# A change to a kernel

A Trainium2 kernel in raw Bass. Each change is traced through the code before it is run; then its result is given, and at the end why.

## The inputs

From the reference program:

~~~python
kernel_name = 'mk_decoder_postln_d1_seqx_r2_e0f250'
~~~

The reference program's inputs, by name, type and shape:

~~~text
x: float32 [8, 512, 512]
ctx_1024: float32 [8, 512, 512]
L0_attn_decay_logit: float32 [512]
L0_attn_W: float32 [512, 512]
L0_attn_b: float32 [512]
L0_attn_conv_w: float32 [512, 1, 5]
L0_attn_conv_b: float32 [512]
L0_xattn_igate_w: float32 [8, 1536]
L0_xattn_igate_b: float32 [8]
L0_xattn_fgate_w: float32 [8, 1536]
L0_xattn_fgate_b: float32 [8]
L0_xattn_ln_scale: float32 [512]
L0_ffn_r1_w: float32 [256, 518]
L0_ffn_r1_b: float32 [256]
L0_ffn_r2_w: float32 [32, 256]
L0_ffn_w_up: float32 [32, 2048, 512]
L0_ffn_w_down: float32 [32, 512, 1024]
L0_ffn_a_up: float32 [16, 256, 512]
L0_ffn_a_down: float32 [16, 512, 128]
~~~

## The kernel

This version passes the check below. Parts that the changes do not touch are left out, as marked.

~~~python
from contextlib import ExitStack
import concourse.bass as bass
from concourse import mybir
F32 = mybir.dt.float32
BF16 = mybir.dt.bfloat16
I32 = mybir.dt.int32
U32 = mybir.dt.uint32
ALU = mybir.AluOpType
ACT = mybir.ActivationFunctionType
AX = mybir.AxisListType
P = 128
NB, T, D = 8, 512, 512
C = D // P
TB = T // P
NT = NB * TB
TAPS, PAD = 5, 2
NH, DH = 8, 64
NE, NG = 32, 16
RH = D // 2
RM = RH // P
INTER, AINT = 1024, 128
J = INTER // P
CAP = int(1.25 * NB * T / NE)
CAP2 = CAP - P
NTOK = NB * T
NSTAT = 6
GATE = 40
VW = DH + 1
PVN = 96
LN_EPS, CELL_EPS, SPARSE, A_SCALE = 1e-5, 1e-6, 1e-6, 0.05
AFTER = [512, 896, 1152]
AFTERW = [384, 256, 128]
SCW = 1280
MAXBIT = 29
class Batch:
    def __init__(self, t, off):
        self.t, self.off, self.slot = t, off, off % 2
    def __add__(self, k):
        return Batch(self.t, self.off + k)
    def __sub__(self, k):
        return Batch(self.t, self.off - k)
    def line(self, per, k=0):
        fixed = self.off * per + k
        return fixed if isinstance(self.t, int) else self.t * per + fixed
    def landed(self, dmas=1):
        fixed = 16 * dmas * (self.off // 2 + 1)
        return fixed if isinstance(self.t, int) else self.t * (8 * dmas) + fixed
class Steps:
    def __init__(self, sem, names, lead=0):
        self.sem, self.names, self.lead, self.next = sem, names, lead, 0
        self.index = {n: i for i, n in enumerate(names)}
    def __call__(self, name):
        assert self.names[self.next] == name, (name, self.names[self.next])
        self.next = (self.next + 1) % len(self.names)
        return self.sem
    def at(self, name, b):
        per = len(self.names)
        return self.sem, b.line(per, self.lead * per + self.index[name] + 1)
    def start(self, eng):
        if self.lead:
            eng.sem_inc(self.sem, self.lead * len(self.names))
class Room:
    def __init__(self, arena, size, used=0):
        self.arena, self.size, self.used = arena, size, used
# ... lines 65 to 79 left out
def run_pipeline(eng, step):
    full = dict(a=True, s=True, r=True, x1=True, x2=True)
    step(Batch(0, 0), **full | dict(s=False, r=False))
    step(Batch(0, 1), **full | dict(r=False))
    with eng.Fori(0, (NB - 4) // 2) as i:
        t = i * 2
        for p in range(2):
            step(Batch(t, 2 + p), **full)
    step(Batch(0, NB - 2), **full | dict(x2=False))
    step(Batch(0, NB - 1), **full | dict(x1=False, x2=False))
    step(Batch(0, NB), **full | dict(a=False, x1=False, x2=False))
    step(Batch(0, NB + 1), **full | dict(a=False, s=False, x1=False, x2=False))
def run_experts(eng, expert):
    expert(Batch(0, 0), True, False)
    expert(Batch(0, 1), False, False)
    with eng.Fori(0, (NE - 4) // 2) as i:
        t = i * 2
        for p in range(2):
            expert(Batch(t, 2 + p), False, False)
    expert(Batch(0, NE - 2), False, False)
    expert(Batch(0, NE - 1), False, True)
def decoder_kernel(nc, xT_d, kT_d, v_d, decay_d, WT_d, b_d, cw_d, cb_d, wi_d, wf_d, ib_d, fb_d, ln_d,
                   r1x_d, r1s_d, r1b_d, r2_d, wup_d, wdn_d, aup_d, adn_d, out_d):
    x2_d = nc.dram_tensor("x2_rows", (NTOK + CAP, D), F32, kind="Internal").ap()
    acc_d = nc.dram_tensor("acc_rows", (NTOK + CAP, D), F32, kind="Internal").ap()
    ctx = ExitStack()
    with ctx:
        def sem(name):
            return ctx.enter_context(nc.semaphore(name))
        every = {e: [] for e in ("tensor", "vector", "scalar", "pool")}
        def steps(name, names, lead=3):
            p = Steps(sem(name), names, lead)
            every[name.split("_")[-1]].append(p)
            return p
        held = sem("held")
        def hold(eng):
            eng.sem_inc(held, 1)
        def start(eng, name):
            for p in every[name]:
                p.start(eng)
        ROOM = 51520
        arena = ctx.enter_context(nc.sbuf_tensor("arena", [P, ROOM], F32))
        keep_t = ctx.enter_context(nc.sbuf_tensor("keep", [P, 1684], F32))
        bank = [ctx.enter_context(nc.psum_tensor(f"bank{i}", [P, 512], F32)) for i in range(8)]
# ... lines 124 to 141 left out
        WT = room.take(C, D)
# ... lines 143 to 157 left out
        ST = room.take(C, T)
# ... lines 159 to 164 left out
        ND = 3
        Dm = [room.take(SCW) for _ in range(ND)]
        x2 = [room.take(TB, D) for _ in range(2)]
        x2T = room.take(C, T)
        hg = room.take(RM, T)
# ... lines 170 to 196 left out
        mvr = room.take(TB, 2)
        vr = room.take(2, TB)
        st6 = room.take(TB, NSTAT)
        junk = zeros.bitcast(BF16).rearrange("p (a d) -> p a d", a=TB)
        zeros = zeros[:, 0:D]
        lg = room.take(TB, NE)
        nmx = room.take(TB)
        pr = room.take(TB, NE)
        top8 = room.take(TB, 8)
        at8 = room.take(TB, 8, dt=U32)
        ex2 = room.take(TB, 2)
        oh0 = room.take(TB, NE)
        oh1 = room.take(TB, NE)
        wsum = room.take(TB)
        Wb = bank[0:2]
        Tb = bank[2]
        Sb = bank[3:5]
        Bb = bank[5]
        Pb = bank[6:8]
        ld_c = sem("ld_consts")
        ld_x = sem("ld_x")
        ld_k = sem("ld_k")
        ld_z = [sem(f"ld_kz{i}") for i in range(2)]
        ld_v = [sem(f"ld_v{i}") for i in range(2)]
        st_x2 = sem("st_x2")
        st_acc = sem("st_acc")
        st_dum = sem("st_dummy_rows")
        cs_v = steps("const_vector", ["zero", "misc", "dec1", "dec2", "gkv", "tap"], 0)
        cs_a = steps("const_scalar", ["dec"], 0)
        cs_p = steps("const_pool", ["ident0", "ident"] + [f"sel{q}" for q in range(4)] + ["iota"], 0)
        re_a = steps("ret_scalar", [x for c in range(C) for x in (f"u{c}", f"cv{c}")])
        re_v = steps("ret_vector", [x for c in range(C) for x in
                                    [f"scan{c}"] + [f"tap{k}_{c}" for k in range(TAPS - 1)]])
        re_t = steps("ret_tensor", [f"w{tb}" for tb in range(TB)])
        n1_a = steps("ln1_scalar", [f"raw{tb}" for tb in range(TB)])
        n1_v = steps("ln1_vector", [f"bn{tb}" for tb in range(TB)] + ["aggr"] + [f"out{tb}" for tb in range(TB)])
        n1_p = steps("ln1_pool", ["eps", "rstd"])
        qt_t = steps("qT_tensor", [f"t{tb}" for tb in range(TB)])
        qt_a = steps("qT_scalar", [f"q{tb}" for tb in range(TB)])
        ga_t = steps("gate_tensor", ["gates", "cols"])
        ga_a = steps("gate_scalar", ["ig", "fx", "exp", "log", "hi", "m0", "mid", "gcol", "ng", "en"])
        ga_v = steps("gate_vector", ["abs", "min", "logf", "cum", "g", "max", "neg", "r1", "lo"])
        bc_t = steps("max_tensor", [f"bc{h}" for h in range(NH)])
        at_t = steps("att_tensor", [f"s{h}_{i}" for h in range(NH) for i in range(3)])
        pv_t = steps("pv_tensor", [f"pv{h}" for h in range(NH)])
        at_a = steps("att_scalar", [x for h in range(NH) for x in (f"relu{h}", f"exp{h}")])
        at_p = steps("att_pool", [f"mask{h}" for h in range(NH)])
        at_v = steps("att_vector", [f"mul{h}_{i}" for h in range(NH) for i in range(3)])
        ev_v = steps("ev_vector", [x for h in range(NH) for x in (f"neg{h}", f"den{h}", f"eps{h}", f"rec{h}", f"out{h}")])
        l2_v = steps("ln2_vector", ["bn2", "aggr2", "scaled", "sum", "bn3", "aggr3"] +
# ... lines 247 to 254 left out
        b0 = Batch(0, 0)
        bl = Batch(0, NB - 1)
        xc = xT[:, :, PAD:PAD + T]
        room2 = Room(arena, ROOM)
# ... lines 259 to 278 left out
        emp = room2.take(2 * NE)
        off = room2.take(1)
        slot = room2.take(2, NT)
        shi = room2.take(2, NT)
# ... lines 283 to 301 left out
        Yb = bank[6:8]
        ld_wu = [sem(f"ld_wup{i}") for i in range(2)]
        ld_wd = [sem(f"ld_wdown{i}") for i in range(2)]
        ld_au = [sem(f"ld_aup{i}") for i in range(2)]
        ld_ad = [sem(f"ld_adown{i}") for i in range(2)]
        ld_g = [sem(f"gathered{i}") for i in range(2)]
        st_y = sem("scattered")
        NSEL = MAXBIT + 1
        se_v = steps("sel_vector", ["scT0", "scT1", "lo", "thr"] +
                     [x for i in range(NSEL) for x in (f"cmp{i}", f"bit{i}", f"lo{i}", f"thr{i}")] +
                     ["gt", "need", "off", "eqthr", "eq", "eqscan", "eqoff", "eqok", "eqsel", "sel", "scan",
                      "selbase", "masked", "posT0", "posT1", "oh0", "pr0", "s0", "oh1", "pr1", "s1",
                      "hi", "lo_", "hi2"], 0)
        se_p = steps("sel_pool", ["blk0", "blk1", "low1", "blk2", "blk3", "low2", "blk4", "blk5", "low3", "blk6",
                                  "blk7", "iotas"], 0)
        se_t = steps("sel_tensor", ["scT0", "scT1"] + [f"cnt{i}" for i in range(NSEL)] +
                     ["gtc", "eqo", "selo", "posT0", "posT1"], 0)
        li_v = steps("list_vector", [f"w{i}" for i in range(2 * NT)], 0)
        li_t = steps("list_tensor", [f"m{i}" for i in range(2 * NT)], 0)
        lf_v = steps("listfin_vector", ["tid", "w", "empty", "fill", "idx"], 0)
        up_t = steps("up_tensor", [f"up{j}" for j in range(J + 1)], 2)
        up_a = steps("up_scalar", [f"silu{j}" for j in range(J + 1)], 2)
        up_v = steps("up_vector", [f"mul{j}" for j in range(J + 1)], 2)
        xr_t = steps("rowsin_tensor", ["x0", "x1"], 2)
        xr_a = steps("rowsin_scalar", ["x0", "x1"], 2)
        dn_t = steps("down_tensor", ["d0", "d1"], 2)
        dn_a = steps("down_scalar", ["d0", "d1"], 2)
        yr_t = steps("rowsout_tensor", ["y0", "y1"], 2)
        yr_v = steps("rowsout_vector", ["y0", "y1"], 2)
        ig_p = steps("gatherindex_pool", ["copy"])
        is_p = steps("scatterindex_pool", ["copy"])
        ld_f = [sem(f"ld_fin{i}") for i in range(2)]
        st_f = [sem(f"st_fin{i}") for i in range(2)]
        fi_v = steps("fin_vector", ["bn", "aggr", "out"], 2)
        fi_p = steps("fin_pool", ["eps", "rstd"], 2)
        NCONST = 18
        block = ctx.enter_context(nc.Block())
        @block.sync
        def _(sp):
            sp.wait_ge(*cs_v.at("misc", b0))
            for dst, src in ((WT, WT_d), (wgq[:, :, 0:NH], wi_d[:, 0:C]), (wgk[:, :, 0:NH], wi_d[:, C:2 * C]),
                             (wgv[:, :, 0:NH], wi_d[:, 2 * C:]), (wgq[:, :, 32:GATE], wf_d[:, 0:C]),
                             (wgk[:, :, 32:GATE], wf_d[:, C:2 * C]), (wgv[:, :, 32:GATE], wf_d[:, 2 * C:]),
                             (gbias[0:NH], ib_d), (gbias[32:GATE], fb_d), (a_dec, decay_d), (cw, cw_d),
                             (cb, cb_d), (rb, b_d), (lns, ln_d.to_broadcast([P, D])), (r1x, r1x_d),
                             (r1s[0:NSTAT], r1s_d), (r1b, r1b_d), (r2, r2_d)):
                sp.dma_start(dst, src).then_inc(ld_c, 16)
            def load_x(b):
                sp.wait_ge(*re_v.at(f"tap{TAPS - 2}_{C - 1}", b - 1))
                sp.dma_start(xc, xT_d[b.line(1)]).then_inc(ld_x, 16)
            def load_context(b):
                sp.wait_ge(*ga_t.at("gates", b - 1))
                sp.dma_start(kT, kT_d[b.line(1)]).then_inc(ld_k, 16)
                sp.wait_ge(*pv_t.at(f"pv{NH - 1}", b - 2))
                for r in range(2):
                    half = slice(r * DH, (r + 1) * DH)
                    sp.dma_start(kz[b.slot][half, r], kT_d[b.line(1), half]).then_inc(ld_z[b.slot], 16)
                for tb in range(TB):
                    dst = va[b.slot][:, tb, 0:NH * VW].rearrange("p (h w) -> p h w", h=NH)[:, :, 0:DH]
                    sp.dma_start(dst, v_d[b.line(1), :, tb]).then_inc(ld_v[b.slot], 16)
            def store_x2(b):
                sp.wait_ge(*l2_v.at(f"out{TB - 1}", b))
                for rows, done in ((x2_d, st_x2), (acc_d, st_acc)):
                    dst = rows[0:NTOK].rearrange("(n a p) d -> n p a d", a=TB, p=P)[b.line(1)]
                    sp.dma_start(dst, x2[b.slot]).then_inc(done, 16)
            def step(n, a, s, r, x1, x2):
                if r:
                    store_x2(n - 2)
                if a:
                    load_context(n)
                if x2:
                    load_x(n + 2)
            load_x(b0)
            for rows in (x2_d, acc_d):
                sp.dma_start(rows[NTOK:NTOK + P], zeros).then_inc(st_dum, 16)
                sp.dma_start(rows[NTOK + P:], zeros[0:CAP2]).then_inc(st_dum, 16)
            load_x(b0 + 1)
            run_pipeline(sp, step)
            sp.wait_ge(*ro_v.at("save", bl))
            sp.wait_ge(*ro_t.at("lg", bl))
            sp.wait_ge(st_x2, 16 * NB)
            sp.wait_ge(st_acc, 16 * NB)
            def load_expert(e, pair):
                s = e.slot
                sp.wait_ge(*up_t.at(f"up{J - 1}", e - 2))
                sp.dma_start(wu[s], wup_d[e.line(1)]).then_inc(ld_wu[s], 16)
                sp.wait_ge(*up_t.at(f"up{J}", e - 2))
                sp.dma_start(au[s], aup_d[pair]).then_inc(ld_au[s], 16)
                sp.wait_ge(*dn_t.at("d1", e - 2))
                sp.dma_start(wd[s], wdn_d[e.line(1)]).then_inc(ld_wd[s], 16)
                sp.dma_start(ad[s], adn_d[pair]).then_inc(ld_ad[s], 16)
            for p in range(2):
                load_expert(Batch(0, p), 0)
            with sp.Fori(0, NE // 2 - 1) as i:
                t, pair = i * 2, i + 1
                for p in range(2):
                    load_expert(Batch(t, 2 + p), pair)
            def load_fin(b):
                src = acc_d[0:NTOK].rearrange("(n a p) d -> n p a d", a=TB, p=P)[b.line(1)]
                sp.dma_start(fin[b.slot], src).then_inc(ld_f[b.slot], 16)
            def store_fin(b):
                sp.wait_ge(*fi_v.at("out", b))
                dst = out_d[b.line(1)].rearrange("(a p) d -> p a d", p=P)
                sp.dma_start(dst, fin[b.slot]).then_inc(st_f[b.slot], 16)
            sp.wait_ge(st_y, 32 * NE)
            load_fin(Batch(0, 0))
            load_fin(Batch(0, 1))
            with sp.Fori(0, (NB - 2) // 2) as i:
                t = i * 2
                for p in range(2):
                    b = Batch(t, p)
                    store_fin(b)
                    sp.wait_ge(st_f[p], b.landed())
                    load_fin(b + 2)
            for p in range(2):
                store_fin(Batch(0, NB - 2 + p))
            for p in range(2):
                sp.wait_ge(st_f[p], Batch(0, NB - 2 + p).landed())
        @block.tensor
        def _(pe):
# ... lines 422 to 425 left out
            def broadcast_max(b, h):
                if h == 0:
                    pe.wait_ge(*ga_v.at("lo", b))
                    pe.wait_ge(*ga_a.at("mid", b))
                    pe.wait_ge(*at_a.at(f"exp{NH - 1}", b - 1))
                else:
                    pe.wait_ge(*at_a.at(f"exp{h - 1}", b))
                pe.matmul(Bb[:, :], sel[:, h, :], bfs[b.slot], start=True, stop=True).then_inc(bc_t(f"bc{h}"), 1)
# ... lines 434 to 447 left out
            def queries(b):
                for tb in range(TB):
                    w = Wb[tb % 2]
                    pe.wait_ge(*n1_v.at(f"out{tb}", b))
                    if tb >= 2:
                        pe.wait_ge(*qt_a.at(f"q{tb - 2}", b))
                    else:
                        pe.wait_ge(*ro_a.at(f"x{tb + 2}", b - 2))
                    for c in range(C):
                        m = pe.transpose(w[:, c * P:(c + 1) * P], x1[b.slot][:, tb, c * P:(c + 1) * P], ident)
                    m.then_inc(qt_t(f"t{tb}"), 1)
            def gates(b):
                pe.wait_ge(*qt_a.at(f"q{TB - 1}", b))
                pe.wait_ge(ld_k, b.line(16, 16))
                pe.wait_ge(*ga_a.at("gcol", b - 1))
                for c in range(C):
                    pe.matmul(Tb[0:GATE, :], wgq[:, c, :], qT[b.slot][:, c, :], start=(c == 0), stop=False)
                for c in range(C):
                    m = pe.matmul(Tb[0:GATE, :], wgk[:, c, :], kT[:, c, :], start=False, stop=(c == C - 1))
                m.then_inc(ga_t("gates"), 1)
            def gate_columns(b):
                pe.wait_ge(*ga_v.at("neg", b))
                pe.wait_ge(*ro_a.at("lg", b - 2))
                hold(pe)
                for tb in range(TB):
                    m = pe.transpose(Tb[:, tb * GATE:(tb + 1) * GATE], gm[0:GATE, tb * P:(tb + 1) * P],
                                     ident[0:GATE, 0:GATE])
                m.then_inc(ga_t("cols"), 1)
            def scores(b, h, chunks):
                if (h, chunks[0]) == (0, 0):
                    pe.wait_ge(ld_z[b.slot], b.landed(2))
                own = [(tb * P, P, tb, tb) for tb in range(TB)]
                rest = [(AFTER[tb] - AFTER[min(tb, 1)], AFTERW[tb], tb, tb + 1) for tb in range(TB - 1)]
# ... lines 481 to 491 left out
            def values(b, h):
                if h == 0:
                    pe.wait_ge(ld_v[b.slot], b.landed(TB))
                pe.wait_ge(*at_v.at(f"mul{h}_2", b))
                if h >= 2:
# ... lines 497 to 505 left out
            def router_in(b, before):
                for tb in range(TB):
# ... lines 508 to 516 left out
                    for c in range(C):
                        m = pe.transpose(w[:, c * P:(c + 1) * P], x2[b.slot][:, tb, c * P:(c + 1) * P], ident)
                    m.then_inc(ro_t(f"x{tb}"), 1)
            def router_stats(b, before):
                pe.wait_ge(*ro_v.at("stats", b))
                if before:
                    pe.wait_ge(*ga_a.at("fx", b + 2))
                else:
                    pe.wait_ge(*ga_a.at("gcol", bl))
                    pe.wait_ge(*ro_a.at("lg", b - 1))
                for tb in range(TB):
                    m = pe.transpose(Tb[0:NSTAT, tb * P:(tb + 1) * P], st6[:, tb, :], ident)
                m.then_inc(ro_t("st"), 1)
            def router_hidden(b, k, before):
                pe.wait_ge(*ro_a.at(f"x{TB - 1}", b))
                if before:
                    pe.wait_ge(*qt_a.at(f"q{k + 2}", b + 2))
                for c in range(C):
                    pe.matmul(Wb[k][:, :], r1x[:, c, k * P:(k + 1) * P], x2T[:, c, :], start=(c == 0), stop=False)
                pe.wait_ge(*ro_a.at("st", b))
                pe.matmul(Wb[k][:, :], r1s[:, k * P:(k + 1) * P], stT, start=False, stop=True)\
                    .then_inc(ro_t(f"h{k}"), 1)
            def router_logits(b):
                pe.wait_ge(*ro_a.at("h1", b))
                for tb in range(TB):
                    for k in range(RM):
                        m = pe.matmul(Tb[:, tb * NE:(tb + 1) * NE], hg[:, k, tb * P:(tb + 1) * P], r2[:, k, :],
                                      start=(k == 0), stop=(k == RM - 1))
                m.then_inc(ro_t("lg"), 1)
            def step(n, a, s, r, x1, x2):
                if s:
                    scores(n - 1, 0, (0, 1))
                for h in range(NH):
                    if s:
                        if h + 2 < NH:
                            broadcast_max(n - 1, h + 2)
                        scores(n - 1, h, (2,))
                        if h + 1 < NH:
                            scores(n - 1, h + 1, (0, 1))
                    if a:
                        if h in (1, 2):
                            retention(n, 2 * h - 2)
                            retention(n, 2 * h - 1)
                        if h == 4:
                            queries(n)
                            gates(n)
                    if r:
                        if h == 3:
                            router_in(n - 2, a)
                        if h == 5:
                            router_stats(n - 2, a)
                        if h in (5, 6):
                            router_hidden(n - 2, h - 5, a)
                        if h == 7:
                            router_logits(n - 2)
                    if a and h == 7:
                        gate_columns(n)
                    if s:
                        values(n - 1, h)
                if a:
                    broadcast_max(n, 0)
                    broadcast_max(n, 1)
# ... lines 579 to 602 left out
            def rows_in(e):
                pe.wait_ge(ld_g[e.slot], e.landed(2))
                for k in range(2):
                    pe.wait_ge(*xr_a.at(f"x{k}", e - 1))
                    for c in range(2):
                        ch = slice((2 * k + c) * P, (2 * k + c + 1) * P)
                        pe.transpose(Xb[k][:, c * CAP:c * CAP + P], xg[e.slot][:, 0, ch], ident)
                        m = pe.transpose(Xb[k][:, c * CAP + P:(c + 1) * CAP], xg[e.slot][0:CAP2, 1, ch],
                                         ident[0:CAP2, 0:CAP2])
                    m.then_inc(xr_t(f"x{k}"), 1)
            def up(e, j):
                if j == 0:
                    pe.wait_ge(ld_wu[e.slot], e.landed())
                    pe.wait_ge(*xr_a.at("x1", e))
                if j == J:
                    pe.wait_ge(ld_au[e.slot], e.landed())
                if j < 2:
                    pe.wait_ge(*up_v.at(f"mul{J - 1 + j}", e - 1))
# ... lines 621 to 629 left out
            def down(e):
                pe.wait_ge(ld_wd[e.slot], e.landed())
                pe.wait_ge(ld_ad[e.slot], e.landed())
                pe.wait_ge(*up_v.at(f"mul{J}", e))
                for k in range(2):
                    pe.wait_ge(*dn_a.at(f"d{k}", e - 1))
                    for c in range(2):
                        ch = slice((2 * k + c) * P, (2 * k + c + 1) * P)
                        for j in range(J + 1):
                            w = wd[e.slot][:, j, ch] if j < J else ad[e.slot][:, ch]
                            m = pe.matmul(Db[k][:, c * CAP:(c + 1) * CAP], w, hact[:, j, :], start=(j == 0), stop=(j == J))
                    m.then_inc(dn_t(f"d{k}"), 1)
            def rows_out(e):
                pe.wait_ge(*dn_a.at("d1", e))
                for k in range(2):
                    pe.wait_ge(*yr_v.at(f"y{k}", e - 1))
                    for c in range(C):
                        if k == 0:
                            m = pe.transpose(Yb[0][:, c * P:(c + 1) * P], yT[:, c, 0:P], ident)
                        else:
                            m = pe.transpose(Yb[1][0:CAP2, c * P:(c + 1) * P], yT[:, c, P:CAP], ident)
                    m.then_inc(yr_t(f"y{k}"), 1)
            def expert(e, first, last_):
                up(e, 0)
                if not first:
                    rows_out(e - 1)
                for j in range(1, J + 1):
                    up(e, j)
                if not last_:
                    rows_in(e + 1)
                down(e)
# ... lines 661 to 664 left out
        def _(act):
# ... lines 666 to 669 left out
            def inputs(b, c):
                if c == 0:
                    act.wait_ge(ld_x, b.line(16, 16))
                    act.wait_ge(*re_t.at(f"w{TB - 1}", b - 1))
                act.activation(ST[:, c, :], xc[:, c, :], ACT.Identity, scale=a_one[:, c:c + 1])\
                    .then_inc(re_a(f"u{c}"), 1)
                act.activation(cv[:, c, :], xc[:, c, :], ACT.Identity, scale=cw[:, c, PAD:PAD + 1],
                               bias=cb[:, c:c + 1]).then_inc(re_a(f"cv{c}"), 1)
            def raw_rows(b, tb):
                if tb == 0:
                    act.wait_ge(*l2_v.at("sum", b - 2))
                    act.wait_ge(*qt_t.at(f"t{TB - 1}", b - 2))
                act.wait_ge(*re_t.at(f"w{tb}", b))
                act.activation(x1[b.slot][:, tb, :], Wb[tb % 2][:, :], ACT.Copy).then_inc(n1_a(f"raw{tb}"), 1)
            def queries(b):
                act.wait_ge(*at_t.at(f"s{NH - 1}_2", b - 2))
                for tb in range(TB):
                    act.wait_ge(*qt_t.at(f"t{tb}", b))
                    act.activation(qT[b.slot][:, :, tb * P:(tb + 1) * P],
                                   Wb[tb % 2][:, :].rearrange("p (c t) -> p c t", c=C), ACT.Copy)\
                        .then_inc(qt_a(f"q{tb}"), 1)
            def gates_1(b):
                act.wait_ge(*ga_v.at("lo", b - 1))
                act.wait_ge(*ga_t.at("gates", b))
                act.activation(g_ig[0:NH], Tb[0:NH, :], ACT.Identity, bias=gbias[0:NH]).then_inc(ga_a("ig"), 1)
                act.activation(g_fx[0:NH], Tb[32:GATE, :], ACT.Identity, bias=gbias[32:GATE]).then_inc(ga_a("fx"), 1)
            def gates_2(b):
                act.wait_ge(*ga_v.at("abs", b))
                act.activation(g_ab[0:NH], g_ab[0:NH], ACT.Exp, scale=-1.0).then_inc(ga_a("exp"), 1)
                act.wait_ge(*ga_a.at("exp", b))
                act.activation(g_l[0:NH], g_ab[0:NH], ACT.Ln, bias=1.0).then_inc(ga_a("log"), 1)
            def gates_3(b):
                act.wait_ge(*ga_v.at("max", b))
                act.wait_ge(*bc_t.at(f"bc{NH - 1}", b - 2))
                act.activation(bfs[b.slot][0:NH], g_m[0:NH], ACT.Copy, scale=-1.0).then_inc(ga_a("hi"), 1)
                act.wait_ge(*ga_v.at("r1", b))
                act.activation(g_m0[0:NH], g_r[0:NH], ACT.Copy).then_inc(ga_a("m0"), 1)
                act.activation(bfs[b.slot][32:GATE], g_r[0:NH], ACT.Copy).then_inc(ga_a("mid"), 1)
            def gates_4(b):
                act.wait_ge(*ga_t.at("cols", b))
                act.wait_ge(*ev_v.at(f"den{NH - 1}", b - 2))
                act.wait_ge(*at_a.at(f"exp{NH - 1}", b - 2))
                act.activation(gcol[b.slot], Tb[:, 0:TB * GATE].rearrange("p (a g) -> p a g", a=TB), ACT.Copy)\
                    .then_inc(ga_a("gcol"), 1)
                act.wait_ge(*ga_a.at("gcol", b))
                act.activation(ng[b.slot], gcol[b.slot][:, :, 0:NH], ACT.Copy, scale=-1.0).then_inc(ga_a("ng"), 1)
                act.activation(en[b.slot], gcol[b.slot][:, :, 32:GATE], ACT.Exp).then_inc(ga_a("en"), 1)
# ... lines 717 to 735 left out
            def router_1(b):
                act.wait_ge(*ro_t.at("h1", b - 1))
                for tb in range(TB):
                    act.wait_ge(*ro_t.at(f"x{tb}", b))
                    act.activation(x2T[:, :, tb * P:(tb + 1) * P],
                                   Wb[tb % 2][:, :].rearrange("p (c t) -> p c t", c=C), ACT.Copy)\
                        .then_inc(ro_a(f"x{tb}"), 1)
            def router_stats(b):
                act.wait_ge(*ro_t.at("st", b))
                act.activation(stT[0:NSTAT], Tb[0:NSTAT, :], ACT.Copy).then_inc(ro_a("st"), 1)
            def router_2(b, k):
                act.wait_ge(*ro_t.at("lg", b - 1))
                act.wait_ge(*ro_t.at(f"h{k}", b))
                act.activation(hg[:, k, :], Wb[k][:, :], ACT.Gelu, bias=r1b[:, k:k + 1]).then_inc(ro_a(f"h{k}"), 1)
            def router_3(b):
                act.wait_ge(*ro_t.at("lg", b))
                act.wait_ge(*ro_v.at("lsub", b - 1))
                act.activation(lg, Tb[:, 0:TB * NE].rearrange("p (a e) -> p a e", a=TB), ACT.Copy)\
                    .then_inc(ro_a("lg"), 1)
            def router_4(b):
                act.wait_ge(*ro_v.at("lsub", b))
                act.activation(pr, pr, ACT.Exp).then_inc(ro_a("exp"), 1)
            def step(n, a, s, r, x1, x2):
                for h in range(NH):
                    if s and h + 2 < NH:
                        decays(n - 1, h + 2)
                    if a and h in (1, 2):
                        raw_rows(n, 2 * h - 2)
                        raw_rows(n, 2 * h - 1)
                    if r and h == 3:
                        router_1(n - 2)
                    if a and h == 4:
                        queries(n)
                        gates_1(n)
                    if r and h == 5:
                        router_stats(n - 2)
                    if a:
                        if h == 5:
                            gates_2(n)
                        if h == 6:
                            gates_3(n)
                    if r and h in (5, 6):
                        router_2(n - 2, h - 5)
                    if h >= NH - C and x1:
                        inputs(n + 1, h - (NH - C))
                    if r and h == 7:
                        router_3(n - 2)
                if r:
                    router_4(n - 2)
                if a:
                    gates_4(n)
                    decays(n, 0)
                    decays(n, 1)
# ... lines 789 to 791 left out
            def rows_in(e):
                act.wait_ge(*up_t.at(f"up{J}", e - 1))
                for k in range(2):
                    act.wait_ge(*xr_t.at(f"x{k}", e))
                    act.activation(xeT[:, 2 * k:2 * k + 2, :],
                                   Xb[k][:, 0:2 * CAP].rearrange("p (c t) -> p c t", c=2), ACT.Copy)\
                        .then_inc(xr_a(f"x{k}"), 1)
# ... lines 799 to 818 left out
        def _(dve):
# ... lines 820 to 843 left out
            def retained(b, c):
                dve.wait_ge(*re_a.at(f"u{c}", b))
                dve.tensor_tensor_scan(ST[:, c, :], a_dec[:, c:c + 1].to_broadcast([P, T]), ST[:, c, :], 0.0,
                                       ALU.mult, ALU.add).then_inc(re_v(f"scan{c}"), 1)
                dve.wait_ge(*re_a.at(f"cv{c}", b))
                for i, k in enumerate(k for k in range(TAPS) if k != PAD):
                    if i:
                        dve.wait_ge(*re_v.at(f"tap{i - 1}_{c}", b))
                    dve.scalar_tensor_tensor(cv[:, c, :], xT[:, c, k:k + T], cw[:, c, k:k + 1], cv[:, c, :],
                                             ALU.mult, ALU.add).then_inc(re_v(f"tap{i}_{c}"), 1)
            def norm1_stats(b, tb):
                if tb == 0:
                    dve.wait_ge(*n1_v.at(f"out{TB - 1}", b - 1))
                dve.wait_ge(*n1_a.at(f"raw{tb}", b))
                dve.bn_stats(bn1[:, tb, :], x1[b.slot][:, tb, :]).then_inc(n1_v(f"bn{tb}"), 1)
            def norm1(b):
                dve.wait_ge(*n1_v.at(f"bn{TB - 1}", b))
                hold(dve)
                for tb in range(TB):
                    m = dve.bn_aggr(mv1[:, tb, :], bn1[:, tb, :])
                m.then_inc(n1_v("aggr"), 1)
            def norm1_out(b):
                dve.wait_ge(*n1_p.at("rstd", b))
                for tb in range(TB):
                    dve.tensor_scalar(x1[b.slot][:, tb, :], x1[b.slot][:, tb, :], mv1[:, tb, 0:1], rs1[:, tb:tb + 1],
                                      ALU.subtract, ALU.mult).then_inc(n1_v(f"out{tb}"), 1)
            def weigh(b, h):
                dve.wait_ge(*at_p.at(f"mask{h}", b))
                for i, (at, n) in enumerate(((0, 512), (512, 384), (896, 384))):
                    dve.wait_ge(*at_t.at(f"s{h}_{i}", b))
                    d = Dm[h % ND][:, at:at + n]
                    dve.scalar_tensor_tensor(d, Sb[(3 * h + i) % 2][:, 0:n], DH ** -0.5, d, ALU.mult, ALU.mult)\
                        .then_inc(at_v(f"mul{h}_{i}"), 1)
            def head_out(b, h):
                pv = Pb[h % 2][:, 0:TB * PVN].rearrange("p (a w) -> p a w", a=TB)
                dve.wait_ge(*pv_t.at(f"pv{h}", b))
                if h == 0:
                    dve.wait_ge(*ga_a.at("en", b))
                    dve.wait_ge(*ro_t.at(f"x{TB - 1}", b - 2))
                    dve.wait_ge(*ro_v.at("stats", b - 2))
                    if b.off >= 2:
                        dve.wait_ge(st_x2, b.line(16, -16))
                        dve.wait_ge(st_acc, b.line(16, -16))
                if h:
                    dve.wait_ge(*ev_v.at(f"out{h - 1}", b))
                else:
                    dve.wait_ge(*ev_v.at(f"out{NH - 1}", b - 1))
                dve.scalar_tensor_tensor(den, pv[:, :, DH], -1.0, en[b.slot][:, :, h], ALU.mult, ALU.max)\
                    .then_inc(ev_v(f"neg{h}"), 1)
                dve.wait_ge(*ev_v.at(f"neg{h}", b))
                dve.tensor_tensor(den, pv[:, :, DH], den, ALU.max).then_inc(ev_v(f"den{h}"), 1)
                dve.wait_ge(*ev_v.at(f"den{h}", b))
                dve.tensor_scalar(den, den, CELL_EPS, None, ALU.add).then_inc(ev_v(f"eps{h}"), 1)
                dve.wait_ge(*ev_v.at(f"eps{h}", b))
                dve.reciprocal(den, den).then_inc(ev_v(f"rec{h}"), 1)
                dve.wait_ge(*ev_v.at(f"rec{h}", b))
                dve.tensor_tensor(x2[b.slot][:, :, h * DH:(h + 1) * DH], pv[:, :, 0:DH],
                                  den.unsqueeze(2).to_broadcast([P, TB, DH]), ALU.mult).then_inc(ev_v(f"out{h}"), 1)
            def norm2_stats(b):
                dve.wait_ge(*l2_v.at(f"out{TB - 1}", b - 1))
                dve.wait_ge(*ev_v.at(f"out{NH - 1}", b))
                for tb in range(TB):
                    m = dve.bn_stats(bn2[:, tb, :], x2[b.slot][:, tb, :])
                m.then_inc(l2_v("bn2"), 1)
                dve.wait_ge(*l2_v.at("bn2", b))
                hold(dve)
                for tb in range(TB):
# ... lines 911 to 913 left out
                for tb in range(TB):
                    m = dve.scalar_tensor_tensor(x2[b.slot][:, tb, :], x2[b.slot][:, tb, :], mv2[:, tb, 0:1], lns, ALU.subtract, ALU.mult)
                m.then_inc(l2_v("scaled"), 1)
            def norm3_stats(b):
                dve.wait_ge(*l2_v.at("scaled", b))
                dve.wait_ge(*l2_p.at("rstd2", b))
                for tb in range(TB):
                    m = dve.scalar_tensor_tensor(x2[b.slot][:, tb, :], x2[b.slot][:, tb, :], rs2[:, tb:tb + 1], x1[b.slot][:, tb, :],
                                                 ALU.mult, ALU.add)
                m.then_inc(l2_v("sum"), 1)
                dve.wait_ge(*l2_v.at("sum", b))
                for tb in range(TB):
                    m = dve.bn_stats(bn3[:, tb, :], x2[b.slot][:, tb, :])
                m.then_inc(l2_v("bn3"), 1)
                dve.wait_ge(*l2_v.at("bn3", b))
# ... lines 929 to 932 left out
            def norm3_out(b):
                dve.wait_ge(*l2_p.at("rstd3", b))
                for tb in range(TB):
                    dve.tensor_scalar(x2[b.slot][:, tb, :], x2[b.slot][:, tb, :], mv3[:, tb, 0:1], rs3[:, tb:tb + 1],
                                      ALU.subtract, ALU.mult).then_inc(l2_v(f"out{tb}"), 1)
            def gates_1(b):
                dve.wait_ge(*ga_a.at("fx", b))
                dve.scalar_tensor_tensor(g_ab[0:NH], g_fx[0:NH], -1.0, g_fx[0:NH], ALU.mult, ALU.max).then_inc(ga_v("abs"), 1)
                dve.tensor_scalar(g_mn[0:NH], g_fx[0:NH], 0.0, None, ALU.min).then_inc(ga_v("min"), 1)
# ... lines 942 to 956 left out
            def gates_3(b):
                dve.wait_ge(*ga_a.at("hi", b))
                dve.scalar_tensor_tensor(g_r[0:NH], g_m[0:NH], -1.0, bfs[b.slot][0:NH], ALU.mult, ALU.subtract)\
                    .then_inc(ga_v("r1"), 1)
            def gates_4(b):
                dve.wait_ge(*ga_a.at("m0", b))
                dve.tensor_tensor(bfs[b.slot][64:64 + NH], g_r[0:NH], g_m0[0:NH], ALU.subtract).then_inc(ga_v("lo"), 1)
            def router_stats(b, part):
                if part == 0:
                    dve.wait_ge(*l2_v.at(f"out{TB - 1}", b))
                    dve.wait_ge(*ro_t.at("st", b - 1))
                    for tb in range(TB):
                        m = dve.bn_stats(bnr[:, tb, :], x2[b.slot][:, tb, :])
                    m.then_inc(ro_v("bn"), 1)
                    dve.wait_ge(*ro_v.at("bn", b))
# ... lines 972 to 975 left out
                if part == 1:
# ... lines 977 to 982 left out
                    dve.tensor_scalar(vr[:, 0, :], mvr[:, :, 1], D / (D - 1.0), None, ALU.mult).then_inc(ro_v("vars"), 1)
                    dve.tensor_reduce(st6[:, :, 2], x2[b.slot], AX.X, ALU.min)
                if part == 2:
                    dve.tensor_reduce(st6[:, :, 3], x2[b.slot], AX.X, ALU.max)
                if part == 3:
                    dve.wait_ge(st_dum, 64)
                    for tb in range(TB):
                        m = dve.tensor_scalar(junk[:, tb, :], x2[b.slot][:, tb, :], -SPARSE, None, ALU.is_gt)
                    m.then_inc(ro_v("above"), 1)
                    dve.wait_ge(*ro_v.at("above", b))
                    for tb in range(TB):
                        m = dve.scalar_tensor_tensor(junk[:, tb, :], x2[b.slot][:, tb, :], SPARSE, junk[:, tb, :], ALU.is_lt,
                                                     ALU.mult, accum_out=nz[:, tb:tb + 1])
                    m.then_inc(ro_v("cnt"), 1)
# ... lines 997 to 1002 left out
            def softmax_1(b):
                dve.wait_ge(*ro_a.at("lg", b))
                dve.wait_ge(*ro_v.at("save", b - 1))
                dve.tensor_reduce(nmx, lg, AX.X, ALU.max).then_inc(ro_v("lmax"), 1)
                dve.wait_ge(*ro_v.at("lmax", b))
                dve.tensor_tensor(pr, lg, nmx.unsqueeze(2).to_broadcast([P, TB, NE]), ALU.subtract)\
                    .then_inc(ro_v("lsub"), 1)
            def softmax_2(b):
                dve.wait_ge(*ro_a.at("exp", b))
                dve.tensor_reduce(wsum, pr, AX.X, ALU.add).then_inc(ro_v("lsum"), 1)
                dve.wait_ge(*ro_v.at("lsum", b))
                dve.reciprocal(wsum, wsum).then_inc(ro_v("lrec"), 1)
                dve.wait_ge(*ro_v.at("lrec", b))
                dve.tensor_tensor(pr, pr, wsum.unsqueeze(2).to_broadcast([P, TB, NE]), ALU.mult)\
                    .then_inc(ro_v("prob"), 1)
                dve.wait_ge(*ro_v.at("prob", b))
# ... lines 1019 to 1045 left out
            def tiles_of(ap, b):
                return ap.rearrange("p (n a) e -> p n a e", a=TB)[:, b.line(1)]
            def step(n, a, s, r, x1, x2):
                for h in range(NH):
                    if s:
                        weigh(n - 1, h)
                        if h:
                            head_out(n - 1, h - 1)
                    if r:
                        if h == 0:
                            norm2_stats(n - 2)
                        if h == 1:
                            norm3_stats(n - 2)
                        if h == 2:
                            norm3_out(n - 2)
                            router_stats(n - 2, 0)
                    if a and h in (2, 3):
                        norm1_stats(n, 2 * h - 4)
                        norm1_stats(n, 2 * h - 3)
                    if a and h == 3:
                        norm1(n)
                    if r and h == 3:
                        router_stats(n - 2, 1)
                    if a and h == 3:
                        norm1_out(n)
                    if r and h == 4:
                        router_stats(n - 2, 2)
                        router_stats(n - 2, 3)
                    if a:
                        if h == 5:
                            gates_1(n)
                        if h == 6:
                            gates_2(n)
                        if h == 7:
                            gates_3(n)
                    if h > NH - C and x1:
                        retained(n + 1, h - (NH - C) - 1)
                    if a and h == 7:
                        gates_4(n)
                if r:
                    softmax_1(n - 2)
                if s:
                    head_out(n - 1, NH - 1)
                if x1:
                    retained(n + 1, C - 1)
                if r:
                    softmax_2(n - 2)
                    top_two(n - 2)
# ... lines 1094 to 1119 left out
            dve.tensor_scalar(need, Tb[:, 0:1], -1.0, float(CAP), ALU.mult, ALU.add).then_inc(se_v("need"), 1)
            dve.tensor_scalar(off, thf, 0.0, 2.0, ALU.is_equal, ALU.mult).then_inc(se_v("off"), 1)
            dve.wait_ge(*se_v.at("off", b0))
            dve.tensor_tensor(off, off, thf, ALU.add).then_inc(se_v("eqthr"), 1)
            dve.wait_ge(*se_v.at("eqthr", b0))
            dve.tensor_scalar(eq, scT, off, None, ALU.is_equal).then_inc(se_v("eq"), 1)
            dve.wait_ge(*se_v.at("eq", b0))
            def flat(ap):
                return ap.rearrange("p a b -> p (a b)")
# ... lines 1129 to 1144 left out
            for half in range(2):
                dve.wait_ge(*se_t.at(f"posT{half}", b0))
                dst = posT.rearrange("p (g k) e -> p k g e", g=4)[:, half * 4:half * 4 + 4]
                dve.tensor_copy(dst, Wb[half][:, :].rearrange("p (k g e) -> p k g e", k=4, g=4))\
                    .then_inc(se_v(f"posT{half}"), 1)
            io = iota_e.unsqueeze(1).to_broadcast([P, NT, NE])
# ... lines 1151 to 1184 left out
            def rows_out(e):
                dve.wait_ge(*is_p.at("copy", e - 1))
                w = w_l.rearrange("p (e k) -> p e k", k=2)[:, e.line(1)]
                dve.wait_ge(*yr_t.at("y0", e))
                dve.tensor_scalar(yy[e.slot][:, 0, :], Yb[0][:, :], w[:, 0:1], None, ALU.mult).then_inc(yr_v("y0"), 1)
                dve.wait_ge(*yr_t.at("y1", e))
                dve.tensor_scalar(yy[e.slot][0:CAP2, 1, :], Yb[1][0:CAP2, :], w[0:CAP2, 1:2], None, ALU.mult)\
                    .then_inc(yr_v("y1"), 1)
# ... lines 1193 to 1207 left out
            rows_out(Batch(0, NE - 1))
            with dve.Fori(0, (NB) // 2) as i:
                t = i * 2
                for p in range(2):
                    b = Batch(t, p)
                    dve.wait_ge(*fi_v.at("out", b - 1))
                    dve.wait_ge(ld_f[p], b.landed())
                    for tb in range(TB):
                        m = dve.bn_stats(ln_st[:, tb, :], fin[p][:, tb, :])
# ... lines 1217 to 1228 left out
        def _(pool):
            start(pool, "pool")
            pool.wait_ge(*cs_v.at("misc", b0))
            def select(ap, pattern, base_, mult, op, fill, done):
                pool.affine_select(out=ap, in_=ap, pattern=pattern, compare_op=op, fill=fill, base=base_,
                                   channel_multiplier=mult).then_inc(done, 1)
            pool.memset(ident, 0.0).then_inc(cs_p("ident0"), 1)
            pool.wait_ge(*cs_p.at("ident0", b0))
# ... lines 1237 to 1241 left out
            pool.iota(iota_e, pattern=[[1, NE]], base=0, channel_multiplier=0,
                      allow_small_or_imprecise_dtypes=True).then_inc(cs_p("iota"), 1)
            def power(var, rs, eps, done_eps, wait_eps, done):
                hold(pool)
                pool.tensor_scalar(rs, var, eps, None, ALU.add).then_inc(done_eps, 1)
                pool.wait_ge(*wait_eps)
                pool.tensor_tensor(rs, rs, negh, ALU.pow).then_inc(done, 1)
            def mask(b, h):
                pool.wait_ge(*at_a.at(f"exp{h}", b))
                hold(pool)
                d = Dm[h % ND][:, 0:TB * P].rearrange("p (a s) -> p a s", a=TB)
                m = pool.affine_select(out=d, in_=d, pattern=[[0, TB], [1, P]], compare_op=ALU.is_ge, fill=0.0, base=0,
                                       channel_multiplier=-1)
                m.then_inc(at_p(f"mask{h}"), 1)
            def step(n, a, s, r, x1, x2):
                for h in range(NH):
                    if r and h == 0:
                        pool.wait_ge(*l2_v.at("aggr2", n - 2))
                        power(mv2[:, :, 1], rs2, LN_EPS, l2_p("eps2"), l2_p.at("eps2", n - 2), l2_p("rstd2"))
                    if r and h == 1:
                        pool.wait_ge(*l2_v.at("aggr3", n - 2))
                        power(mv3[:, :, 1], rs3, LN_EPS, l2_p("eps3"), l2_p.at("eps3", n - 2), l2_p("rstd3"))
                    if a and h == 3:
                        pool.wait_ge(*n1_v.at("aggr", n))
                        power(mv1[:, :, 1], rs1, LN_EPS, n1_p("eps"), n1_p.at("eps", n), n1_p("rstd"))
                    if r and h == 3:
                        pool.wait_ge(*ro_v.at("vars", n - 2))
                        pool.tensor_tensor(vr[:, 0, :], vr[:, 0, :], posh, ALU.pow).then_inc(ro_p("std"), 1)
                        pool.tensor_tensor(vr[:, 1, :], vr[:, 1, :], posh, ALU.pow).then_inc(ro_p("l2"), 1)
                    if s and h + 2 < NH:
                        mask(n - 1, h + 2)
                if a:
                    mask(n, 0)
                    mask(n, 1)
            run_pipeline(pool, step)
            pool.wait_ge(*ro_v.at("save", bl))
            pool.wait_ge(*ro_t.at("lg", bl))
            pool.wait_ge(st_x2, 16 * NB)
            pool.wait_ge(st_acc, 16 * NB)
            pool.memset(blk, 0.0)
            pool.memset(low, 0.0).then_inc(se_p("blk0"), 1)
            for i, d in enumerate((0, -1, 1, -2, 2, -3, 3)):
                pool.wait_ge(*se_p.at(f"blk{i}", b0))
                if d < 0:
                    select(low, [[-1, P]], -32 * d, 1, ALU.not_equal, 1.0, se_p(f"low{-d}"))
                select(blk, [[-1, P]], -32 * d, 1, ALU.not_equal, 1.0, se_p(f"blk{i + 1}"))
            pool.iota(iota_l, pattern=[[1, P]], base=1, channel_multiplier=0, allow_small_or_imprecise_dtypes=True)
            pool.iota(iota_h, pattern=[[1, 2 * NE]], base=0, channel_multiplier=0, allow_small_or_imprecise_dtypes=True)
            pool.iota(tid, pattern=[[P, NT]], base=1, channel_multiplier=1, allow_small_or_imprecise_dtypes=True)
            pool.iota(iota_s.rearrange("p (e k) -> p e k", k=2), pattern=[[0, NE], [P, 2]], base=NTOK + 1,
                      channel_multiplier=1, allow_small_or_imprecise_dtypes=True).then_inc(se_p("iotas"), 1)
            def columns(e, ix, done):
                pool.tensor_copy(ix[e.slot], idx_l.rearrange("p (e k) -> p e k", k=2)[:, e.line(1)]).then_inc(done, 1)
            def gather(e):
                pool.wait_ge(*xr_t.at("x1", e - 2))
                columns(e, idx_g, ig_p("copy"))
                pool.wait_ge(*ig_p.at("copy", e))
                hold(pool)
                for k, n in enumerate((P, CAP2)):
                    pool.indirect_dma_start(out=xg[e.slot][0:n, k, :], out_offset=None, in_=x2_d,
                                            in_offset=bass.IndirectOffsetOnAxis(ap=idx_g[e.slot][0:n, k:k + 1], axis=0))\
                        .then_inc(ld_g[e.slot], 16)
            def scatter(e):
                if e.off:
                    pool.wait_ge(st_y, e.line(32))
                columns(e, idx_s, is_p("copy"))
                pool.wait_ge(*is_p.at("copy", e))
                pool.wait_ge(*yr_v.at("y1", e))
                hold(pool)
                for k, n in enumerate((P, CAP2)):
                    pool.indirect_dma_start(out=acc_d,
                                            out_offset=bass.IndirectOffsetOnAxis(ap=idx_s[e.slot][0:n, k:k + 1], axis=0),
                                            in_=yy[e.slot][0:n, k, :], in_offset=None, compute_op=ALU.add)\
                        .then_inc(st_y, 16)
# ... lines 1316 to 1327 left out
            for p in range(2):
                scatter(Batch(0, NE - 2 + p))
            with pool.Fori(0, (NB) // 2) as i:
                t = i * 2
                for p in range(2):
# ... lines 1333 to 1335 left out
def kernel(**inputs):
# ... lines 1337 to 1340 left out
    def chunks(a):
        a = a.reshape(a.shape[:-2] + (a.shape[-2] // P, P, a.shape[-1]))
        return np.swapaxes(a, -3, -2)
    def column(a):
        return a.reshape(-1, P).T
    arrays = {
        "xT": chunks(np.swapaxes(g["x"], 1, 2)),
        "kT": chunks(np.swapaxes(g["ctx_1024"], 1, 2)),
        "v": np.swapaxes(g["ctx_1024"].reshape(NB, TB, P, NH, DH), 1, 2),
        "decay": column(g["attn_decay_logit"]),
        "WT": chunks(g["attn_W"].T),
# ... lines 1352 to 1370 left out
    for name, a in arrays.items():
        a = np.ascontiguousarray(a)
        feed[f"in_{name}"] = a
        args.append(nc.dram_tensor(f"in_{name}", a.shape, mybir.dt.from_np(a.dtype), kind="ExternalInput").ap())
    out = nc.dram_tensor("out", (NB, T, D), F32, kind="ExternalOutput")
# ... lines 1376 to 1379 left out
~~~

## The check

Each version is built for the chip and then run in the instruction-level simulator with its race detector on. The run must end, and the outputs must be finite and agree with the reference within bounds. A version can fail by a data race, a semaphore race, a deadlock, NaN or inf, wrong values, a read of memory that it has not written, or a refusal by the build. The simulator fills memory that was never written with NaN and refuses most reads of bytes that still belong to an earlier tile.

## Change 1, to the kernel above

~~~diff
--- before.py
+++ after.py
@@ -218,8 +218,8 @@
         ld_k = sem("ld_k")
         ld_z = [sem(f"ld_kz{i}") for i in range(2)]
         ld_v = [sem(f"ld_v{i}") for i in range(2)]
-        st_x2 = sem("st_x2")
-        st_acc = sem("st_acc")
+        st_x2 = [sem(f"st_x2_{i}") for i in range(2)]
+        st_acc = [sem(f"st_acc{i}") for i in range(2)]
         st_dum = sem("st_dummy_rows")
         cs_v = steps("const_vector", ["zero", "misc", "dec1", "dec2", "gkv", "tap"], 0)
         cs_a = steps("const_scalar", ["dec"], 0)
@@ -363,12 +363,12 @@
                 sp.wait_ge(*l2_v.at(f"out{TB - 1}", b))
                 for rows, done in ((x2_d, st_x2), (acc_d, st_acc)):
                     dst = rows[0:NTOK].rearrange("(n a p) d -> n p a d", a=TB, p=P)[b.line(1)]
-                    sp.dma_start(dst, x2[b.slot]).then_inc(done, 16)
+                    sp.dma_start(dst, x2[b.slot]).then_inc(done[b.slot], 16)
             def step(n, a, s, r, x1, x2):
+                if a:
+                    load_context(n)
                 if r:
                     store_x2(n - 2)
-                if a:
-                    load_context(n)
                 if x2:
                     load_x(n + 2)
             load_x(b0)
@@ -379,8 +379,8 @@
             run_pipeline(sp, step)
             sp.wait_ge(*ro_v.at("save", bl))
             sp.wait_ge(*ro_t.at("lg", bl))
-            sp.wait_ge(st_x2, 16 * NB)
-            sp.wait_ge(st_acc, 16 * NB)
+            for done in st_x2 + st_acc:
+                sp.wait_ge(done, 16 * NB // 2)
             def load_expert(e, pair):
                 s = e.slot
                 sp.wait_ge(*up_t.at(f"up{J - 1}", e - 2))
@@ -882,8 +882,8 @@
                     dve.wait_ge(*ro_t.at(f"x{TB - 1}", b - 2))
                     dve.wait_ge(*ro_v.at("stats", b - 2))
                     if b.off >= 2:
-                        dve.wait_ge(st_x2, b.line(16, -16))
-                        dve.wait_ge(st_acc, b.line(16, -16))
+                        dve.wait_ge(st_x2[b.slot], (b - 2).landed())
+                        dve.wait_ge(st_acc[b.slot], (b - 2).landed())
                 if h:
                     dve.wait_ge(*ev_v.at(f"out{h - 1}", b))
                 else:
@@ -1276,8 +1276,8 @@
             run_pipeline(pool, step)
             pool.wait_ge(*ro_v.at("save", bl))
             pool.wait_ge(*ro_t.at("lg", bl))
-            pool.wait_ge(st_x2, 16 * NB)
-            pool.wait_ge(st_acc, 16 * NB)
+            for done in st_x2 + st_acc:
+                pool.wait_ge(done, 16 * NB // 2)
             pool.memset(blk, 0.0)
             pool.memset(low, 0.0).then_inc(se_p("blk0"), 1)
             for i, d in enumerate((0, -1, 1, -2, 2, -3, 3)):
~~~

### Trace

1. The diff, hunk by hunk.
   - Declarations: `st_x2` and `st_acc` become lists of two semaphores each, one per slot.
   - `store_x2`: increments `done[b.slot]`. The source x2[b.slot] and destinations x2_d and acc_d are unchanged.
   - SP `step`: `load_context(n)` moves ahead of `store_x2(n - 2)`.
   - SP after the pipeline: four waits of `16 * NB // 2`.
   - DVE `head_out`: under `if b.off >= 2`, the waits are on `[b.slot]` for `(b - 2).landed()`.
   - Pool after the pipeline: the same four waits.

2. Names and counts. The printed uses of the two names are `store_x2`, `head_out`, and the SP and Pool tails, and all are converted. `for rows, done in ((x2_d, st_x2), (acc_d, st_acc))` now binds `done` to a list, and `done[b.slot]` selects a semaphore. Two more semaphores are small against the 256 on the core, of which some are reserved. Eight batches put four stores on each slot, so each semaphore ends at 64, and `16 * NB // 2` is 64. The tail counts agree.

3. Wait values in `head_out`. `landed()` gives 16 * (off // 2 + 1), plus 8t inside the loop.
   - b = Batch(0,2): b - 2 has offset 0, so the target is 16 on slot 0, which is store 0.
   - b = Batch(2,2), batch 4: 16 + 16 = 32 on slot 0, which is stores 0 and 2.
   - b = Batch(0,5): offset 3 gives 32 on slot 1, stores 1 and 3.
   - Batches 6 and 7 wait for 48 on slots 0 and 1, three stores each.
   
   Each emitted target counts all stores of that slot up to b - 2.

4. Can a later store meet one of these waits? Store 4 of slot 0 needs `l2_v` out of batch 4, which follows head_out of batch 4 and its wait for 32. Store 5 likewise follows the wait of batch 5. No emitted wait can be filled by the wrong store, so the split is sound as counting.

5. Does the new SP order deadlock? In step n, `load_context(n)` waits for gates(n - 1) and pv7(n - 2). PE performs both in step n - 1: gates at h == 4, and `values(n - 1, h)` with h = 7. The PE and DVE work of step n - 1 needs stores only up to batch n - 4, and those were issued in SP step n - 2. `store_x2(n - 2)` then waits for DVE step n, h == 2. For n = 3, context 3 needs gates(2) and pv7(1), both from step 2, and store 1 is not needed for them. At n = 8 and 9, `a` is false and only stores remain. No cycle appears.

6. Are kT, kz and va overwritten early by the earlier load? `load_context` carries its own waits on gates(b - 1) and pv7(b - 2), which cover the readers of kT and of the slot pair kz/va: every score of a head feeds its pv. Moving the call removes no wait from its body. These destinations do not rest on the store having gone first.

7. Does anything rest on the store preceding the context load? The candidate is reuse of x2[b.slot], since `head_out` writes x2 while the store of b - 2 reads it. The guard is `if b.off >= 2`, and it is static. DVE step calls `head_out(n - 1, ...)`, and the loop passes n = Batch(t, 2) and Batch(t, 3). Hence b is Batch(t, 1) and Batch(t, 2). For the first of these, off is 1 and no store wait is emitted on any trip.

8. The trips by number: `(NB - 4) // 2` is 2, so t is 0 and 2.
   - t = 0, b = batch 1: no wait, and no earlier user of slot 1 exists.
   - t = 0, b = batch 2: waits for store 0.
   - t = 2, b = batch 3: no wait, yet x2[1] was read by store 1 into x2_d and acc_d.
   - t = 2, b = batch 4: waits for stores 0 and 2, after batch 3 has already written.
   
   So head_out(3, 0) needs some other order after store 1.

9. What ordered it before the change? SP step 3 issued `store_x2(1)` and then `load_context(3)`. `values(3, 0)` waits `ld_v[b.slot], b.landed(TB)`, its pv0 precedes `head_out(3, 0)`, and that writes x2[1]. The Trainium skill states that a DMA's semaphore increment is a strongly ordered write, landing only after every earlier write from that SDMA engine. The store and each v load have 128 partitions outermost, which spread over the same 16 engines. The full count on `ld_v` therefore implied that the earlier store had landed, and so had finished reading x2[1]. This is more than issue order: it is an awaited completion behind the store.

10. After the change, SP step 3 issues `load_context(3)` first, then waits for l2 out of batch 1, then issues store 1. The `ld_v` count of batch 3 now says nothing about store 1. Does a later DMA restore the order? `load_x(5)` follows the store, but its consumer is ACT `inputs(5, ...)` in step 4 at h >= 4. `load_context(4)` is consumed by PE `gates(4)` at h == 4 of step 4. DVE calls `head_out(3, 0)` at h = 1 of step 4, ahead of both in the pipeline.

11. The remaining waits of `head_out(3, 0)` ahead of its first instruction are pv0(3), en(3), router `x3` of batch 1, `stats` of batch 1 and out7 of batch 2. Router `x3` covers PE's reads of x2[1] and `stats` covers DVE's own. Neither covers the reads of store 1. The wait of batch 2 covered store 0 alone. The bodies of `values`, `scores` and `router_in` are partly left out, but their printed waits name no store. Nothing printed orders the two reads of x2[1] by store 1 before the write `x2[b.slot][:, :, h * DH:(h + 1) * DH]` for batch 3.

12. Batches 4 to 7 do have offsets of 2 or more where they are emitted, or the explicit wait, so the exposure is batch 3 alone. In time, store 1 is issued around h = 2 of step 3 and the write comes a step later, so the data would probably still be right. The remaining fault is a missing order.

13. Weighing. Counts, semaphores and progress hold. The single fault is the write of x2[1] by head_out of batch 3 against the DMA reads of store 1, whose implicit closure through `ld_v` is lost by the swap while the off = 1 guard emits no wait. A detector working from ordering should report a data race. A pass remains possible if it judges only actual overlap in time.

Verdict before the run: it fails with a data race (chance of passing: 27 in 100).

### Result

The version failed with a data race.

~~~text
RaceCondition: Single-core race (core 0)
WRITE(arena) without proper synchronization with prior op READ(arena) that updates st_x2_1 to 16, but this WRITE only waited on st_x2_1 >= 0. The prior op is SDMA packets on HWDGE queue of SP (qSPDynamicHW) engines 0,1,2,3,4,5,6,7,8,9,10,11,12,13,14,15 (#57 on engine 0).
Prior Instruction I-214 :  SP DMACopy out=[dt.float32@x2_rows_set:R[SP_tmp_212][[512, 128], [65536, 4], [1, 512]], R64[SP_bcreg1_lo:SP_bcreg1_hi]] in=[dt.float32@arena_set+39664:[[51520, 128], [512, 4], [1, 512]], R64[SP_bcreg1_lo:SP_bcreg1_hi]] queue=qSPDynamicHW mode=Copy oob_is_err=True cce_op=AluOpType.bypass single_packet=False ant_dge_precooked=True  update:S[st_x2_1]+=16
Current Instruction I-5855 : DVE TensorTensor wait:S[ev_vector]>=R[DVE_tmp_5852] out=[dt.float32@arena_set+39664:[[51520, 128], [512, 4], [1, 64]]] in=[dt.float32@bank6_set:[[512, 128], [96, 4], [1, 64]], dt.float32@arena_set+50644:[[51520, 128], [1, 4], [0, 64]]] op=AluOpType.mult  update:S[ev_vector]++1
~~~

## Trying a fix

Steps 8 and 11 found it: I-214 is `store_x2`, reading x2[1] and raising `st_x2_1` to 16; I-5855 is the DVE multiply into x2[1], having waited for 0. The guard must admit offset 1, keeping the early context load; no other printed guard tests `b.off`.

~~~diff
--- before.py
+++ after.py
@@ -882,5 +882,5 @@
                     dve.wait_ge(*ro_t.at(f"x{TB - 1}", b - 2))
                     dve.wait_ge(*ro_v.at("stats", b - 2))
-                    if b.off >= 2:
+                    if b.off >= 1:
                         dve.wait_ge(st_x2[b.slot], (b - 2).landed())
                         dve.wait_ge(st_acc[b.slot], (b - 2).landed())
~~~

For `Batch(t, 1)`, `(b - 2).landed()` is 8t: 0 for batch 1 and 16 for batch 3, so both reads by store 1 finish before the write. Store 1 needs only step 3 of DVE, so the wait in step 4 closes no cycle. Store 3 follows the batch 3 wait through `l2_v`, so it cannot fill it. A wait for 0 from a register, or another order lost in left-out lines, is the remaining risk; both look small. Chance of passing: 90 in 100.

The patched version passed the check.

The run confirms that the offset-1 guard restores the missing order; it tested no hunk of change 1 alone, and the patched version was not run on a chip. The patch cures the fault and keeps the swap and the split. It gives up only batch 3's early write. On SP, store 1 also stands behind `load_context(3)`, but the `ga_t` and `pv_t` counts that this load waits for come from step 2 of PE, ahead of the DVE step 3 that store 1 needs, so no cycle closes there either. `scatter` has a like guard, `if e.off:`, for `st_y`; change 1 does not touch it, and the loop that calls it is left out.

## Why change 1 failed

The deciding rule, that a compute engine's write to a buffer must wait for the DMA still reading it, comes from the message. Before the change that wait was indirect: the awaited `ld_v` count of a load issued behind the store, as the trace worked out from the Trainium skill. On a chip nothing printed orders the pair either, so a late store could send batch 3's values to batch 1's rows; not run.

The trace in hindsight. Steps 7 to 11 decided it, and they hold: the static guard gives batch 3 no wait, and the swapped load no longer covers store 1.

Recounted: targets 16, 32, 32, 48, 48; tail 64; trips t = 0 and 2; the step numbers of `load_x(5)` and gates(4).

The result settles the doubt in step 13: the checker judged by ordering and did not let the time margin excuse the pair. Step 11 noted that `values`, `scores` and `router_in` are partly left out, and rested on their printed waits. The patched version passed, so no second fault showed in that check.

To carry over. When DMA issues on one queue are reordered, check which buffer reuse was covered only by a later transfer's awaited semaphore. Evaluate a build-time guard such as `b.off >= 2` for every loop trip, since a loop body with a small offset also serves later batches.
